# A change to a kernel

A Trainium2 kernel in raw Bass. Each change is traced through the code before it is run; then its result is given, and at the end why.

## The inputs

From the reference program:

~~~python
kernel_name = 'mk_xattn_seq_d2_seqx_r8_897d04'
~~~

The reference program's inputs, by name, type and shape:

~~~text
x: float32 [64, 64, 256]
ctx_2048: float32 [64, 64, 256]
mask_1x1xSxS2_fc1: float32 [1, 1, 64, 64]
mask_Bx1xSxS2_ff1: float32 [64, 1, 64, 64]
mask_BxS2_bf1: bool [64, 64]
L0_xattn_ln1_s: float32 [256]
L0_xattn_ln1_b: float32 [256]
L0_xattn_w_qkv: float32 [256, 768]
L0_xattn_b_qkv: float32 [768]
L0_xattn_w_ao: float32 [256, 256]
L0_xattn_b_ao: float32 [256]
L0_xattn_ln2_s: float32 [256]
L0_xattn_ln2_b: float32 [256]
L0_xattn_w_q: float32 [256, 256]
L0_xattn_b_q: float32 [256]
L0_xattn_w_kv: float32 [256, 512]
L0_xattn_b_kv: float32 [512]
L0_xattn_w_co: float32 [256, 256]
L0_xattn_b_co: float32 [256]
L0_xattn_ln3_s: float32 [256]
L0_xattn_ln3_b: float32 [256]
L0_xattn_w1: float32 [256, 1024]
L0_xattn_b1: float32 [1024]
L0_xattn_w2: float32 [1024, 256]
L0_xattn_b2: float32 [256]
L1_xattn_Wq: float32 [256, 256]
L1_xattn_Wk: float32 [256, 256]
L1_xattn_Wv: float32 [256, 256]
L1_xattn_Wo: float32 [256, 256]
L1_xattn_ln_gamma: float32 [256]
L1_xattn_ln_beta: float32 [256]
L1_xattn_gate: float32 [1]
~~~

## The kernel

This version passes the check below. Parts that the changes do not touch are left out, as marked.

~~~python
from contextlib import ExitStack
import concourse.bass as bass
from concourse import mybir
F32 = mybir.dt.float32
F32R = mybir.dt.float32r
U8 = mybir.dt.uint8
ALU = mybir.AluOpType
ACT = mybir.ActivationFunctionType
AX = mybir.AxisListType
NB, S, H = 64, 64, 256
NH = 16
HD = H // NH
FF = 4 * H
P = 128
TILE = P // S
T = 2
UB = T * TILE
TOK = UB * S
U = NB // UB
KC = H // P
R = 4
BL = 4
NPAIR = NH // 2
HALVES = 2
VW = HD + 1
BANK = 512
EPS = 1e-5
OFF = 10000.0
FAR = 1e30
STAGES = "PABMC"
LAG = {s: n for n, s in enumerate(STAGES)}
FIRST = len(STAGES)
TAIL = len(STAGES) - 1
PJ = ["C.xT", "C.K", "A.zT", "C.Q", "B.V", "M.zT", "B.zT", "B.K", "B.Q", "M.H1", "M.H0", "M.H2", "A.K",
      "A.Q", "M.H3", "A.V", "C.OT", "M.cT", "M.Y0", "C.AO", "B.OT", "M.V", "B.AO", "A.OT", "M.Y1", "A.AO"]
PJ_BANKS = 4
S_USES = ["S_C", "S_B", "T_C", "S_A", "T_B", "T_A"]
ATT = "CBA"
GELU = 4
def unit(stage, i):
    return i - LAG[stage]
def active(stage, i):
    return not isinstance(i, int) or 0 <= unit(stage, i) < U
def starts(stage, i):
    return isinstance(i, int) and unit(stage, i) == 0
def pj_bank(name):
    return PJ.index(name) % PJ_BANKS
def pj_uses(b):
    return PJ[b::PJ_BANKS]
def pj_use(name, i):
    names = pj_uses(pj_bank(name))
    if isinstance(i, int):
        return sum(active(n[0], j) for j in range(i) for n in names) + sum(
            active(n[0], i) for n in names[:names.index(name) + 1])
    return pj_use(name, FIRST) + (i - FIRST) * len(names)
def score_use_before(use, i):
    k = S_USES.index(use)
    if not isinstance(i, int):
        n = S_USES[k - 1]
        return (n, unit(n[2], i) + 1) if k else (n, unit(n[2], i))
    done = [(n, unit(n[2], j) + 1) for j in range(i) for n in S_USES if active(n[2], j)]
    done += [(n, unit(n[2], i) + 1) for n in S_USES[:k] if active(n[2], i)]
    return done[-1] if done else None
def value_use(a, i):
    return ("M.V", i - 1) if a == "C" else (f"{a}.V", i)
def before(a, i):
    if not isinstance(i, int):
        n = ATT.index(a)
        return (ATT[n - 1], unit(ATT[n - 1], i) + 1) if n else (ATT[-1], unit(ATT[-1], i))
    done = [(x, unit(x, j) + 1) for j in range(i) for x in ATT if active(x, j)]
    done += [(x, unit(x, i) + 1) for x in ATT[:ATT.index(a)] if active(x, i)]
    return done[-1] if done else None
def build(nc, d, out):
    ctx = ExitStack()
    with ctx:
        def sb(name, shape, dt=F32):
            return ctx.enter_context(nc.sbuf_tensor(name, shape, dt))
        def ps(name):
            return ctx.enter_context(nc.psum_tensor(name, [P, BANK], F32))
        def sem(name):
            return ctx.enter_context(nc.semaphore(name))
        WCOLS = {"A_qkv": (3 * H, KC), "A_o": (H, KC), "B_q": (H, KC), "B_kv": (2 * H, KC),
# ... lines 83 to 92 left out
        BQ, BK, BV, BH = {"A": 0, "B": 6}, {"A": 2, "B": 20, "C": 16}, {"A": 4, "B": 22, "C": 18}, 8
# ... lines 94 to 103 left out
        z = {"A": sb("z_A", [P, T, H]), "B": sb("z_B", [P, T, H]), "M": sb("z_M", [P, T, H]),
             "C": ctx_c}
# ... lines 106 to 123 left out
        OP = {"A.zT": op["zT_A"], "M.cT": op["cT_C"], "B.zT": op["zT_B"],
              "B.cT": op["cT_B"], "C.xT": op["xT_C"], "M.zT": op["zT_M"],
              "A.OT": op["oT_AC"], "B.OT": op["oT_B"], "C.OT": op["oT_AC"]}
        q2 = sb("q2", [P, KC, UB, 2, S])
        k2 = sb("k2", [P, KC, UB, 2, S])
        vz = {a: sb(f"vz_{a}", [P, T, 2, NPAIR, VW]) for a in "ABC"}
        prob = {"B": sb("prob_B", [P, R, BL, TILE * S]),
                "A": sb("prob_AC", [P, R, BL, TILE * S])}
# ... lines 132 to 138 left out
        s_banks = ctx.enter_context(nc.psum_tensor("s_bank", [P, R, BANK], F32))
# ... lines 140 to 143 left out
        carried, setup_hi, setup_lo = sem("carried"), sem("setup_hi"), sem("setup_lo")
        bias_sum, bias_done, gate_done, masks_done = (sem(n) for n in ("bias_sum", "bias_done", "gate_done", "masks_done"))
        exponents_set, ones_set = sem("exponents_set"), sem("ones_set")
        x_in_s, ctxb_s, ctxc_s, maskb_s, maskc_s = (sem(n) for n in ("x_in_s", "ctxb_s", "ctxc_s", "maskb_s", "maskc_s"))
# ... lines 148 to 172 left out
        LN = {"A": 0, "B": 1, "M": 2, "C": 3}
        LN_STAGE = {"A": "P", "B": "B", "M": "B", "C": "M"}
# ... lines 175 to 180 left out
        def rows(name):
            return d[name].rearrange("(k p) c -> p k c", p=P)
        def flat(t):
            return t.rearrange("p a b c -> p (a b c)")
        bufA, bufB, bufM = flat(prob["A"][:, :, :, :]), flat(prob["B"][:, :, :, :]), flat(g[:, :, :, :])
        bufx, bufy = (t[:, :, :].rearrange("p a b -> p (a b)") for t in (x3, y))
        BATCHES = [[("A_qkv", "A", bufA, 0), ("A_o", None, bufA, 6 * H)],
# ... lines 188 to 196 left out
        def pieces_until(batch):
            return sum(len(b) for b in BATCHES[:batch + 1])
        def row_scale(scaled, k):
            return gate_t[:, 0:1] if scaled == "gate" else lnvec[:, LN[scaled], 0, k:k + 1]
        def of_tile(m, a, r):
            t = r // HALVES
            m = m[:, :, :] if a == "A" else m[:, t * TILE:(t + 1) * TILE, :]
            return m.rearrange("p b k -> p (b k)").unsqueeze(1).broadcast_to([P, BL, TILE * S])
        CARRY = {"A": (pj_bank("A.zT") + 1) % PJ_BANKS, "B": pj_bank("A.OT"),
                 "C": min(set(range(PJ_BANKS)) - {pj_bank("A.OT"), pj_bank("A.AO")})}
        block = ctx.enter_context(nc.Block())
        FEATURE = {"A.Q": ("A.zT", "A_qkv", 0), "A.K": ("A.zT", "A_qkv", H),
# ... lines 209 to 211 left out
        TOKEN = {"A.V": ("A.zT", "A_qkv", 2 * H), "B.V": ("B.cT", "B_kv", H), "M.V": ("M.cT", "C_v", 0),
                 "A.AO": ("A.OT", "A_o", 0), "B.AO": ("B.OT", "B_o", 0), "C.AO": ("C.OT", "C_o", 0)}
        def run(eng, body, first, last):
            for i in range(first, last + 1):
                body(i)
        LAST = U - 1 + TAIL
        @block.sync
        def _(sp):
            def rest(dst, src):
                sp.dma_start(dst, src).then_inc(rest_in, 16)
            def load(batch):
                for b, name, scaled, dst, kc in pieces:
                    if b == batch:
                        sp.dma_start(dst, rows("w_" + name)).then_inc(weights_in[batch], 16)
            def value(x):
                return x if isinstance(x, int) else sp.snap(x)
            def tokens_in(i):
                if active("P", i):
                    u = unit("P", i)
                    if not isinstance(i, int) or u:
                        sp.wait_ge(ln_done["A"], u)
                        sp.wait_ge(xb_done["A"], u)
                    sp.dma_start(x_in[:, :, :], x_d[i]).then_inc(x_in_s, 16)
# ... lines 235 to 278 left out
        def _(pe):
            def carry_shifts(batches, bank):
                for batch, name, scaled, w, kc in pieces:
                    if batch not in batches or scaled not in LN:
                        continue
                    pe.wait_ge(weights_in[batch], 16 * len(BATCHES[batch]))
                    shift = lnvec[:, LN[scaled], 1, :]
                    cols = WCOLS[name][0]
                    at = {"A_qkv": 0, "B_q": 6, "M_1": 8, "C_k": 16, "C_v": 18}[name]
                    for m in range(cols // P):
                        for k in range(KC):
                            last = nc.tensor.matmul(pj[bank][:, at + m:at + m + 1], w[:, k, m * P:(m + 1) * P],
                                                    shift[:, k:k + 1], start=(k == 0), stop=(k == KC - 1))
                last.then_inc(carried, 1)
            def wait_weights(batch):
                pe.wait_ge(setup_lo, pieces_until(batch))
            def claim(name, i):
                n = pj_use(name, i) - 1
                if not isinstance(n, int) or n:
                    pe.wait_ge(pj_free[pj_bank(name)], n)
                return pj[pj_bank(name)]
            def turn(name, src, i):
                bank = claim(name, i)
                for k in range(KC):
                    for t in range(T):
                        at = k * TOK + t * P
                        last = nc.tensor.transpose(bank[:, at:at + P], src[:, t, k * P:(k + 1) * P], ident[:, :])
                last.then_inc(pj_full[pj_bank(name)], 1)
            def parts(x, w):
                return ((x[0], w_hi[w]), (x[1], w_hi[w]), (x[0], w_lo[w]))
            def feature_major(name, i):
                src, w, col = FEATURE[name]
                j = i - 1 if (name, src) == ("C.K", "M.cT") else i
                if src == "B.cT":
                    pe.wait_ge(ctx_low, unit("B", i) + 1)
                else:
                    pe.wait_ge(pj_free[pj_bank(src)], pj_use(src, j))
                bank = claim(name, i)
                for m in range(2):
                    n = 0
# ... lines 319 to 325 left out
            def token_major(name, i):
                src, w, col = TOKEN[name]
                if src == "B.cT":
                    pe.wait_ge(ctx_low, unit("B", i) + 1)
                else:
                    pe.wait_ge(pj_free[pj_bank(src)], pj_use(src, i))
                bank = claim(name, i)
                for t in range(T):
                    n = 0
                    for k in range(KC):
                        for x, wt in parts(OP[src], w):
                            last = nc.tensor.matmul(bank[:, t * H:(t + 1) * H], x[:, k, t * P:(t + 1) * P],
                                                    wt[:, k, col:col + H],
                                                    start=(n == 0), stop=(n == 3 * KC - 1))
                            n += 1
                last.then_inc(pj_full[pj_bank(name)], 1)
            def mlp_out(t, part, i):
                u = unit("M", i)
                pe.wait_ge(h_lo_done, GELU * u + GELU // 2 * (part + 1))
                bank = pj[pj_bank(f"M.Y{t}")] if part else claim(f"M.Y{t}", i)
                for k in range(part * FF // P // 2, (part + 1) * FF // P // 2):
                    for n, (x, wt) in enumerate(((h_hi, w_hi["M_2"]), (h_lo, w_hi["M_2"]), (h_hi, w_lo["M_2"]))):
                        last = nc.tensor.matmul(bank[:, 0:H], x[:, k, t * P:(t + 1) * P],
                                                wt[:, k, :], start=(k == 0 and n == 0),
                                                stop=(k == FF // P - 1 and n == 2))
                if part:
                    last.then_inc(pj_full[pj_bank(f"M.Y{t}")], 1)
            def wait_score_banks(use, i, r):
                if b := score_use_before(use, i):
                    if b[0][0] == "S":
                        pe.wait_ge(masked[b[0][2]], R * (b[1] - 1) + r + 1)
                    else:
                        pe.wait_ge(normed[b[0][2]], T * (b[1] - 1) + r // HALVES + 1)
            def scores(a, t, i):
                if t == 0:
                    for name in (f"{a}.Q", f"{a}.K"):
                        pe.wait_ge(pj_free[pj_bank(name)], pj_use(name, i))
                wait_score_banks(f"S_{a}", i, HALVES * (t + 1) - 1)
                for c in range(KC):
                    for b2 in range(TILE):
                        for half in range(HALVES):
                            rows_ = slice(half * S, (half + 1) * S)
                            bank = s_bank[t * HALVES + half].rearrange(
                                "p (c s b k) -> p c s b k", c=KC, s=2, b=TILE)
                            mm = nc.tensor.matmul(bank[:, c, :, b2, :],
                                                  q2[rows_, c, t * TILE + b2].rearrange("p e q -> p (e q)"),
                                                  k2[rows_, c, t * TILE + b2], start=True, stop=True)
                            if (c, b2) == (KC - 1, TILE - 1):
                                mm.then_inc(scored[a], 1)
            def turn_probs(a, r, i):
                wait_score_banks(f"T_{a}", i, r)
                pe.wait_ge(shifted[a], R * unit(a, i) + r + 1)
                for n in range(BL):
                    last = nc.tensor.transpose(s_bank[r][:, n * P:(n + 1) * P], prob[a][:, r, n, :], ident[:, :])
                last.then_inc(turned[a], 1)
            def values(a, t, i):
                u = unit(a, i)
                if t == 0:
                    name, j = value_use(a, i)
                    pe.wait_ge(pj_free[pj_bank(name)], pj_use(name, j))
                pe.wait_ge(turned_in[a], R * u + HALVES * (t + 1))
                pe.wait_ge(const_in, 16)
                for m in range(NPAIR):
                    half, n = divmod(m, BL)
                    for e in range(2):
                        for b2 in range(TILE):
                            rows_ = slice(b2 * S, (b2 + 1) * S)
                            mm = nc.tensor.matmul(
                                s_banks[e * S:(e + 1) * S, t * HALVES + b2, m * VW:(m + 1) * VW],
                                prob[a][rows_, t * HALVES + half, n, e * S:(e + 1) * S],
                                vz[a][rows_, t, e, m, :], start=True, stop=True)
                            if (m, e) == (NPAIR - 1, 1):
                                mm.then_inc(summed[a], 1)
            def turn_out(a, i):
                name = f"{a}.OT"
                pe.wait_ge(normed[a], T * (unit(a, i) + 1))
                bank = claim(name, i)
                for b in range(UB):
                    last = nc.tensor.transpose(bank[:, b * P:(b + 1) * P],
                                               o[a][:, b].rearrange("p m f -> p (m f)"), ident[:, :])
                last.then_inc(pj_full[pj_bank(name)], 1)
            def body(i):
                if starts("B", i):
                    pe.wait_ge(bias_done, 3)
                if active("C", i):
                    pe.wait_ge(tokens["M"], T * (unit("C", i) + 1))
                    turn("C.xT", x3, i)
                    feature_major("C.K", i)
                if active("A", i):
                    pe.wait_ge(ln_done["A"], unit("A", i) + 1)
                    turn("A.zT", z["A"], i)
                if active("C", i):
                    feature_major("C.Q", i)
                if active("B", i):
                    if starts("B", i):
                        wait_weights(1)
                    token_major("B.V", i)
                if active("C", i):
                    scores("C", 0, i)
                if active("M", i):
                    pe.wait_ge(ln_done["M"], unit("M", i) + 1)
                    turn("M.zT", z["M"], i)
                if active("C", i):
                    scores("C", 1, i)
                if active("B", i):
                    pe.wait_ge(ln_done["B"], unit("B", i) + 1)
                    turn("B.zT", z["B"], i)
                    feature_major("B.K", i)
                    feature_major("B.Q", i)
                if active("M", i):
                    if starts("M", i):
                        wait_weights(2)
                    feature_major("M.H1", i)
                    feature_major("M.H0", i)
                if active("B", i):
                    scores("B", 0, i)
                if active("M", i):
                    feature_major("M.H2", i)
                if active("B", i):
                    scores("B", 1, i)
                if active("C", i):
                    turn_probs("C", 0, i)
                if active("A", i):
                    if starts("A", i):
                        wait_weights(0)
                        pe.wait_ge(bias_done, 1)
                    feature_major("A.K", i)
                if active("C", i):
                    turn_probs("C", 1, i)
                    turn_probs("C", 2, i)
                    turn_probs("C", 3, i)
                if active("A", i):
                    feature_major("A.Q", i)
                if active("C", i):
                    values("C", 0, i)
                    values("C", 1, i)
                if active("M", i):
                    feature_major("M.H3", i)
                if active("A", i):
                    token_major("A.V", i)
                if active("C", i):
                    turn_out("C", i)
                if active("A", i):
                    scores("A", 0, i)
                    scores("A", 1, i)
                if active("M", i):
                    pe.wait_ge(ln_done["C"], unit("M", i) + 1)
                    turn("M.cT", ctx_c, i)
                    if starts("M", i):
                        wait_weights(4)
                    mlp_out(0, 0, i)
                if active("B", i):
                    turn_probs("B", 0, i)
                    turn_probs("B", 1, i)
                if active("C", i):
                    token_major("C.AO", i)
                if active("B", i):
                    turn_probs("B", 2, i)
                    turn_probs("B", 3, i)
                    values("B", 0, i)
                    values("B", 1, i)
                if active("M", i):
                    mlp_out(0, 1, i)
                if active("B", i):
                    turn_out("B", i)
                if active("A", i):
                    turn_probs("A", 0, i)
                    turn_probs("A", 1, i)
                if active("M", i):
                    token_major("M.V", i)
                if active("A", i):
                    turn_probs("A", 2, i)
                    turn_probs("A", 3, i)
                    values("A", 0, i)
                    values("A", 1, i)
                if active("B", i):
                    token_major("B.AO", i)
                if active("A", i):
                    if starts("A", i):
                        claim("A.OT", i)
                        carry_shifts((1, 2), CARRY["B"])
                        pe.wait_ge(bias_done, 2)
                    turn_out("A", i)
                    if starts("A", i):
                        carry_shifts((3,), CARRY["C"])
                if active("M", i):
                    mlp_out(1, 0, i)
                    mlp_out(1, 1, i)
                if active("A", i):
                    token_major("A.AO", i)
            pe.wait_ge(const_in, 16)
            carry_shifts((0,), CARRY["A"])
            run(pe, body, 1, LAST)
        @block.scalar
        def _(act):
            act.wait_ge(const_in, 16)
            def high_weights(batches):
                for batch, name, scaled, w, kc in pieces:
                    if batch not in batches:
                        continue
                    act.wait_ge(weights_in[batch], 16 * len(BATCHES[batch]))
                    if scaled:
                        for k in range(kc):
                            last = nc.scalar.activation(w_hi[name][:, k, :], w[:, k, :], ACT.Copy,
                                                        scale=row_scale(scaled, k))
                    else:
                        last = nc.scalar.activation(w_hi[name][:, :, :], w, ACT.Copy)
                    last.then_inc(setup_hi, 1)
            high_weights((0,))
            act.wait_ge(rest_in, REST)
            nc.scalar.activation(gate_t[:, :], gate[:, :], ACT.Tanh).then_inc(gate_done, 1)
            act.wait_ge(gate_done, 1)
            def high_part(name, i, used_by=None, bias_cols=None):
                if used_by and (not isinstance(i, int) or pj_use(used_by[0], used_by[1])):
                    act.wait_ge(pj_full[pj_bank(used_by[0])], pj_use(used_by[0], used_by[1]))
                act.wait_ge(pj_full[pj_bank(name)], pj_use(name, i))
                bank = pj[pj_bank(name)]
                hi = OP[name][0]
                if bias_cols is None:
                    last = nc.scalar.activation(hi[:, :, :].rearrange("p k t -> p (k t)"), bank[:, :], ACT.Copy)
                else:
                    turned_o = bank[:, :].rearrange("p (b e q) -> p e b q", b=UB, e=2)
                    for e in range(KC):
                        last = nc.scalar.activation(hi[:, e, :].rearrange("p (b q) -> p b q", b=UB), turned_o[:, e],
                                                    ACT.Identity, bias=bias[:, bias_cols + e:bias_cols + e + 1])
                last.then_inc(hi_done[name], 1)
            def high_ctx(i):
                u = unit("B", i)
                if u:
                    act.wait_ge(pj_full[pj_bank("B.K")], pj_use("B.K", i - 1))
                act.wait_ge(ctxb_s, 16 * (u + 1))
                nc.scalar.activation(OP["B.cT"][0][:, :, :], ctx_b[:, :, :], ACT.Copy).then_inc(hi_done["B.cT"], 1)
            def wait_scores_before(a, i):
                if b := before(a, i):
                    act.wait_ge(scored[b[0]], R * b[1])
            def queries(a, i):
                name = f"{a}.Q"
                act.wait_ge(pj_full[pj_bank(name)], pj_use(name, i))
                q_all = pj[pj_bank(name)][:, :].rearrange("p (m b q) -> p m b q", m=KC, b=UB)
                for e in range(2):
                    if a == "C":
                        last = nc.scalar.activation(q2[:, :, :, e, :], q_all, ACT.Copy, scale=qscale[:, e:e + 1])
                    else:
                        for m in range(KC):
                            last = nc.scalar.activation(q2[:, m, :, e, :], q_all[:, m], ACT.Identity,
                                                        bias=qbias[:, "AB".index(a), e, m:m + 1],
                                                        scale=qscale[:, e:e + 1])
                last.then_inc(pj_free[pj_bank(name)], 1)
            def keys(a, i):
                name = f"{a}.K"
                wait_scores_before(a, i)
                act.wait_ge(pj_full[pj_bank(name)], pj_use(name, i))
                k_all = pj[pj_bank(name)][:, :].rearrange("p (m b k) -> p m b k", m=KC, b=UB)
                for s in range(2):
                    for m in range(KC):
                        last = nc.scalar.activation(k2[:, m, :, s, :], k_all[:, m], ACT.Identity,
                                                    bias=kbias[:, "ABC".index(a), s, m:m + 1],
                                                    scale=parity[:, 2 + s:3 + s])
                last.then_inc(pj_free[pj_bank(name)], 1)
            def exps(a, r, i):
                act.wait_ge(turned[a], R * unit(a, i) + r + 1)
                nc.scalar.activation(prob[a][:, r, :, :].rearrange("p n k -> p (n k)"), s_bank[r][:, :],
                                     ACT.Exp).then_inc(turned_in[a], 1)
            def normalised(l, src, i):
                u, n = unit(LN_STAGE[l], i), LN[l]
                act.wait_ge(ln_shift[l], u + 1)
                for t in range(T):
                    last = nc.scalar.activation(z[l][:, t, :], src[:, t, :], ACT.Identity,
                                                bias=mrstd[:, n, t:t + 1], scale=rstd[:, n, t:t + 1])
                last.then_inc(ln_done[l], 1)
            def gelus(m, i):
                name = f"M.H{m}"
                u = unit("M", i)
                act.wait_ge(pj_full[pj_bank(name)], pj_use(name, i))
                if not isinstance(i, int) or u:
                    act.wait_ge(h_lo_done, GELU * (u - 1) + m + 1)
                bank = pj[pj_bank(name)]
                for k in range(2):
                    c = BH + 2 * m + k
                    last = nc.scalar.activation(g[:, m, k, :], bank[:, k * TOK:(k + 1) * TOK],
                                                ACT.Gelu_apprx_tanh, bias=bias[:, c:c + 1])
                last.then_inc(pj_free[pj_bank(name)], 1)
            def body(i):
                if active("B", i):
                    high_ctx(i)
                if active("C", i):
                    high_part("C.xT", i, ("C.Q", i - 1))
                    keys("C", i)
                    queries("C", i)
                if active("A", i):
                    high_part("A.zT", i, ("A.V", i - 1))
                if active("B", i):
                    normalised("B", x1, i)
                if active("M", i):
                    high_part("M.zT", i, ("M.H3", i - 1))
                if active("B", i):
                    high_part("B.zT", i, ("B.Q", i - 1))
                    keys("B", i)
                    queries("B", i)
                if active("M", i):
                    if starts("M", i):
                        act.wait_ge(setup_lo, pieces_until(4))
                    gelus(0, i)
                    gelus(1, i)
                    gelus(2, i)
                if active("C", i):
                    exps("C", 0, i)
                if active("M", i):
                    normalised("C", ctx_c, i)
                if active("C", i):
                    exps("C", 1, i)
                    exps("C", 2, i)
                    exps("C", 3, i)
                if active("A", i):
                    keys("A", i)
                    queries("A", i)
                if active("M", i):
                    gelus(3, i)
                if active("C", i):
                    high_part("C.OT", i, ("A.AO", i - 1), BV["C"])
                if active("M", i):
                    high_part("M.cT", i, ("C.K", i))
                if active("B", i):
                    exps("B", 0, i)
                    exps("B", 1, i)
                    exps("B", 2, i)
                    exps("B", 3, i)
                    if starts("B", i):
                        high_weights((4,))
                    high_part("B.OT", i, ("B.AO", i - 1), BV["B"])
                if active("P", i):
                    normalised("A", x_in, i)
                if active("A", i):
                    exps("A", 0, i)
                    exps("A", 1, i)
                    exps("A", 2, i)
                    exps("A", 3, i)
                    if starts("A", i):
                        high_weights((1, 2))
                    high_part("A.OT", i, ("C.AO", i), BV["A"])
                    if starts("A", i):
                        high_weights((3,))
# ... lines 668 to 671 left out
        def _(dve):
# ... lines 673 to 678 left out
            def low_weights(batch):
                for n, (b, name, scaled, w, kc) in enumerate(pieces):
                    if b != batch:
                        continue
                    dve.wait_ge(setup_hi, n + 1)
                    hi = w_hi[name][:, :, :].bitcast(F32)
                    if scaled:
                        for k in range(kc):
                            last = nc.vector.scalar_tensor_tensor(w_lo[name][:, k, :], w[:, k, :], row_scale(scaled, k),
                                                                  hi[:, k, :], ALU.mult, ALU.subtract)
                    else:
                        last = nc.vector.tensor_tensor(w_lo[name][:, :, :], w, hi, ALU.subtract)
                    last.then_inc(setup_lo, 1)
            def finish_biases(stage, done):
                dve.wait_ge(carried, done)
                c0, c1 = {"A": (0, 6), "B": (6, 16), "C": (16, 20)}[stage]
                bank = pj[CARRY[stage]]
                nc.vector.tensor_tensor(bias[:, c0:c1], bank[:, c0:c1], bias_in[:, c0:c1], ALU.add).then_inc(bias_sum, 1)
                if stage == "A":
                    nc.vector.tensor_copy(bias[:, 20:24], bias_in[:, 20:24]).then_inc(bias_sum, 1)
                dve.wait_ge(bias_sum, done + 1)
                for e in range(2):
                    if stage != "C":
                        nc.vector.tensor_scalar(qbias[:, "AB".index(stage), e, :], bias[:, BQ[stage]:BQ[stage] + KC],
                                                qscale[:, e:e + 1], None, ALU.mult)
                    last = nc.vector.tensor_scalar(kbias[:, "ABC".index(stage), e, :], bias[:, BK[stage]:BK[stage] + KC],
                                                   parity[:, 2 + e:3 + e], None, ALU.mult)
                last.then_inc(bias_done, 1)
            def low_part(name, i, bias_cols=None):
                dve.wait_ge(hi_done[name], unit(name[0], i) + 1)
                bank = pj[pj_bank(name)]
                hi, lo = OP[name]
                hi = hi[:, :, :].bitcast(F32)
                if bias_cols is None:
                    last = nc.vector.tensor_tensor(lo[:, :, :].rearrange("p k t -> p (k t)"), bank[:, :],
                                                   hi.rearrange("p k t -> p (k t)"), ALU.subtract)
                else:
                    turned_o = bank[:, :].rearrange("p (b e q) -> p e b q", b=UB, e=2)
                    for e in range(KC):
                        last = nc.vector.scalar_tensor_tensor(
                            lo[:, e, :].rearrange("p (b q) -> p b q", b=UB), turned_o[:, e],
                            bias[:, bias_cols + e:bias_cols + e + 1],
                            hi[:, e, :].rearrange("p (b q) -> p b q", b=UB), ALU.add, ALU.subtract)
                last.then_inc(pj_free[pj_bank(name)], 1)
            def low_ctx(i):
                dve.wait_ge(hi_done["B.cT"], unit("B", i) + 1)
                hi, lo = OP["B.cT"]
                nc.vector.tensor_tensor(lo[:, :, :], ctx_b[:, :, :], hi[:, :, :].bitcast(F32),
                                        ALU.subtract).then_inc(ctx_low, 1)
            def value_rows(a, name, i):
                dve.wait_ge(pj_full[pj_bank(name)], pj_use(name, i))
                dst = vz[a][:, :, :, :, :].rearrange("p t e m v -> p (t e m) v")[:, :, 0:HD]
                nc.vector.tensor_copy(dst, pj[pj_bank(name)][:, :].rearrange("p (n f) -> p n f", f=HD)).then_inc(
                    pj_free[pj_bank(name)], 1)
            def mask_scores(a, r, i):
                dve.wait_ge(scored[a], R * unit(a, i) + r + 1)
                m, f = {"A": (maskA, ALU.mult), "B": (maskB, ALU.mult), "C": (maskC_off, ALU.add)}[a]
                nc.vector.tensor_tensor(prob[a][:, r, :, :], s_bank[r][:, :].rearrange("p (n k) -> p n k", n=BL),
                                        of_tile(m, a, r), f).then_inc(masked[a], 1)
            def row_max(a, r, i):
                dve.wait_ge((masked if a == "C" else offset)[a], R * unit(a, i) + r + 1)
                nc.vector.tensor_reduce(rmax[a][:, r, :], prob[a][:, r, :, :].rearrange("p n (b k) -> p (n b) k", b=TILE),
                                        AX.X, ALU.max).then_inc(maxed[a], 1)
            def normalise(a, t, i):
                u = unit(a, i)
                dve.wait_ge(summed[a], TILE * (T * u + t + 1))
                sums = s_banks[:, t * HALVES:(t + 1) * HALVES, 0:NPAIR * VW].rearrange(
                    "p b (m v) -> p b m v", v=VW)
                nc.vector.reciprocal(rden[a][:, t, :, :], sums[:, :, :, HD]).then_inc(inverted[a], 1)
                dve.wait_ge(inverted[a], T * u + t + 1)
                nc.vector.tensor_tensor(
                    o[a][:, t * TILE:(t + 1) * TILE, :, :], sums[:, :, :, 0:HD],
                    rden[a][:, t, :, :].unsqueeze(3).broadcast_to([P, TILE, NPAIR, HD]),
                    ALU.mult).then_inc(normed[a], 1)
            def tokens_out(stage, bank_use, dst, residual, i):
                dve.wait_ge(pj_full[pj_bank(bank_use)], pj_use(bank_use, i))
                nc.vector.tensor_tensor(dst[:, :, :].rearrange("p t c -> p (t c)"), pj[pj_bank(bank_use)][:, :],
                                        residual[:, :, :].rearrange("p t c -> p (t c)"),
                                        ALU.add).then_inc(tokens[stage], 1)
            def mlp_tokens(t, i):
                name = f"M.Y{t}"
                dve.wait_ge(pj_full[pj_bank(name)], pj_use(name, i))
                nc.vector.tensor_tensor(x3[:, t, :], pj[pj_bank(name)][:, 0:H], xb["M"][:, t, :],
                                        ALU.add).then_inc(tokens["M"], 1)
                dve.wait_ge(tokens["M"], T * unit("M", i) + t + 1)
                free(name)
            def moments(l, src, u):
                n = LN[l]
                for t in range(T):
                    last = nc.vector.bn_stats(stats[:, n, t, :], src[:, t, :])
                last.then_inc(ln_stats[l], 1)
                if u:
                    dve.wait_ge(ln_shift[l], u)
                dve.wait_ge(ln_stats[l], u + 1)
                for t in range(T):
                    last = nc.vector.bn_aggr(mv[:, n, t, :], stats[:, n, t, :])
                last.then_inc(ln_aggr[l], 1)
                dve.wait_ge(ln_aggr[l], u + 1)
                nc.vector.tensor_scalar(mean_neg[:, n, :], mv[:, n, :, 0], -1.0, None, ALU.mult)
                nc.vector.tensor_scalar(var_eps[:, n, :], mv[:, n, :, 1], EPS, None, ALU.add).then_inc(ln_mv[l], 1)
            def body(i):
                if active("A", i):
                    if starts("A", i):
                        dve.wait_ge(rest_in, REST)
                        nc.vector.tensor_scalar(maskA_off[:, :, :], maskA[:, :, :], 1.0, OFF, ALU.subtract,
                                                ALU.mult).then_inc(masks_done, 1)
                        dve.wait_ge(gate_done, 1)
                        low_weights(0)
                        finish_biases("A", 1)
                if active("C", i):
                    low_part("C.xT", i)
                if active("B", i):
                    low_ctx(i)
                    dve.wait_ge(tokens["A"], unit("B", i) + 1)
                    moments("B", x1, unit("B", i))
                    value_rows("B", "B.V", i)
                if active("A", i):
                    low_part("A.zT", i)
                if active("C", i):
                    dve.wait_ge(maskc_off_s, unit("C", i) + 1)
                    mask_scores("C", 0, i)
                    mask_scores("C", 1, i)
                if active("M", i):
                    low_part("M.zT", i)
                if active("C", i):
                    mask_scores("C", 2, i)
                if active("B", i):
                    low_part("B.zT", i)
                    if starts("B", i):
                        low_weights(2)
                        low_weights(3)
                if active("M", i):
                    if starts("M", i):
                        low_weights(4)
                if active("B", i):
                    dve.wait_ge(maskb_s, 32 * (unit("B", i) + 1))
                    if unit("B", i):
                        dve.wait_ge(offset["B"], R * unit("B", i))
                    nc.vector.tensor_scalar(maskB_off[:, :, :], maskB[:, :, :], 1.0, OFF, ALU.subtract,
                                            ALU.mult).then_inc(maskb_off_s, 1)
                if active("C", i):
                    row_max("C", 0, i)
                    mask_scores("C", 3, i)
                    row_max("C", 1, i)
                    row_max("C", 2, i)
                    row_max("C", 3, i)
                if active("M", i):
                    dve.wait_ge(ctxc_s, 16 * (unit("M", i) + 1))
                    moments("C", ctx_c, unit("M", i))
                if active("B", i):
                    dve.wait_ge(maskb_s, 32 * (unit("B", i) + 1))
                    mask_scores("B", 0, i)
                    mask_scores("B", 1, i)
                if active("M", i):
                    dve.wait_ge(maskc_s, 16 * (unit("M", i) + 1))
                    nc.vector.tensor_scalar(maskC_off[:, :, :], maskC[:, :, :], 1.0, FAR, ALU.subtract,
                                            ALU.mult).then_inc(maskc_off_s, 1)
                if active("B", i):
                    mask_scores("B", 2, i)
                    mask_scores("B", 3, i)
                    row_max("B", 0, i)
                if active("P", i):
                    dve.wait_ge(x_in_s, 16 * (unit("P", i) + 1))
                    moments("A", x_in, unit("P", i))
                if active("M", i):
                    high_h(0, i)
                    high_h(1, i)
                if active("B", i):
                    row_max("B", 1, i)
                    row_max("B", 2, i)
                    row_max("B", 3, i)
                if active("C", i):
                    normalise("C", 0, i)
                if active("M", i):
                    high_h(2, i)
                if active("C", i):
                    normalise("C", 1, i)
                if active("M", i):
                    high_h(3, i)
                if active("C", i):
                    low_part("C.OT", i, BV["C"])
                if active("A", i):
                    mask_scores("A", 0, i)
                    value_rows("A", "A.V", i)
                    mask_scores("A", 1, i)
                    mask_scores("A", 2, i)
                    row_max("A", 0, i)
                    mask_scores("A", 3, i)
                if active("B", i):
                    normalise("B", 0, i)
                if active("A", i):
                    row_max("A", 1, i)
                if active("B", i):
                    normalise("B", 1, i)
                if active("M", i):
                    low_part("M.cT", i)
                if active("A", i):
                    row_max("A", 2, i)
                    row_max("A", 3, i)
                    if starts("A", i):
                        finish_biases("B", 2)
                if active("B", i):
                    low_part("B.OT", i, BV["B"])
                if active("C", i):
                    if unit("C", i):
                        dve.wait_ge(stored, 16 * unit("C", i))
                    tokens_out("C", "C.AO", y, x3, i)
                    dve.wait_ge(tokens["C"], unit("C", i) + 1)
                    free("C.AO")
                if active("M", i):
                    dve.wait_ge(xb_done["M"], unit("M", i) + 1)
                    mlp_tokens(0, i)
                if active("A", i):
                    normalise("A", 0, i)
                    normalise("A", 1, i)
                if active("M", i):
                    value_rows("C", "M.V", i)
                if active("B", i):
                    dve.wait_ge(xb_done["B"], unit("B", i) + 1)
                    if unit("B", i):
                        dve.wait_ge(xb_done["M"], unit("B", i))
                        dve.wait_ge(ln_done["M"], unit("B", i))
                    tokens_out("B", "B.AO", x2, xb["B"], i)
                    dve.wait_ge(tokens["B"], unit("B", i) + 1)
                    free("B.AO")
                    moments("M", x2, unit("B", i))
                if active("A", i):
                    low_part("A.OT", i, BV["A"])
                    if starts("A", i):
                        low_weights(1)
                        finish_biases("C", 3)
                if active("M", i):
                    mlp_tokens(1, i)
                if active("A", i):
                    dve.wait_ge(xb_done["A"], unit("A", i) + 1)
                    if unit("A", i):
                        dve.wait_ge(xb_done["B"], unit("A", i))
                        dve.wait_ge(ln_done["B"], unit("A", i))
                    tokens_out("A", "A.AO", x1, xb["A"], i)
                    dve.wait_ge(tokens["A"], unit("A", i) + 1)
                    free("A.AO")
            def free(name):
                nc.vector.nop().then_inc(pj_free[pj_bank(name)], 1)
            def high_h(m, i):
                u = unit("M", i)
                if not isinstance(i, int) or u:
                    dve.wait_ge(pj_full[pj_bank("M.Y1")], pj_use("M.Y1", i - 1))
                dve.wait_ge(pj_free[pj_bank(f"M.H{m}")], pj_use(f"M.H{m}", i))
                nc.vector.tensor_copy(h_hi[:, 2 * m:2 * m + 2, :], g[:, m, :, :]).then_inc(h_hi_done, 1)
            run(dve, body, 0, LAST)
        @block.gpsimd
        def _(pool):
            nc.gpsimd.memset(half[:, :], -0.5).then_inc(exponents_set, 1)
            pool.wait_ge(exponents_set, 1)
            def rstds(l, i, stage):
                n, u = LN[l], unit(stage, i)
                if u:
                    pool.wait_ge(ln_done[l], u)
                pool.wait_ge(ln_mv[l], u + 1)
                nc.gpsimd.tensor_tensor(rstd[:, n, :], var_eps[:, n, :], half[:, :], ALU.pow).then_inc(ln_rstd[l], 1)
                pool.wait_ge(ln_rstd[l], u + 1)
                nc.gpsimd.tensor_tensor(mrstd[:, n, :], mean_neg[:, n, :], rstd[:, n, :],
                                        ALU.mult).then_inc(ln_shift[l], 1)
            def residual(stage, src, k, u):
                nc.gpsimd.tensor_tensor(xb[stage][:, :, :], src[:, :, :],
                                        brow[:, k, :].unsqueeze(1).broadcast_to([P, T, H]),
                                        ALU.add).then_inc(xb_done[stage], 1)
            def add_offset(a, r, i):
                pool.wait_ge(masked[a], R * unit(a, i) + r + 1)
                p3 = prob[a][:, r, :, :]
                nc.gpsimd.tensor_tensor(p3, p3, of_tile(maskA_off if a == "A" else maskB_off, a, r),
                                        ALU.add).then_inc(offset[a], 1)
            def shift(a, r, i):
                pool.wait_ge(maxed[a], R * unit(a, i) + r + 1)
                p3 = prob[a][:, r, :, :].rearrange("p n (b k) -> p (n b) k", b=TILE)
                nc.gpsimd.tensor_tensor(p3, p3, rmax[a][:, r, :].unsqueeze(2).broadcast_to(
                    [P, BL * TILE, S]), ALU.subtract).then_inc(shifted[a], 1)
            def low_h(m, i):
                u = unit("M", i)
                pool.wait_ge(h_hi_done, GELU * u + m + 1)
                nc.gpsimd.tensor_tensor(h_lo[:, 2 * m:2 * m + 2, :], g[:, m, :, :],
                                        h_hi[:, 2 * m:2 * m + 2, :].bitcast(F32), ALU.subtract).then_inc(h_lo_done, 1)
            def body(i):
                if active("A", i):
                    if starts("A", i):
                        pool.wait_ge(rest_in, REST)
                        pool.wait_ge(masks_done, 2)
                if active("B", i):
                    rstds("B", i, "B")
                    residual("B", x1, 1, unit("B", i))
                if active("A", i):
                    residual("A", x_in, 0, unit("A", i))
                if active("C", i):
                    shift("C", 0, i)
                    shift("C", 1, i)
                    shift("C", 2, i)
                if active("M", i):
                    rstds("C", i, "M")
                if active("C", i):
                    shift("C", 3, i)
                if active("B", i):
                    pool.wait_ge(maskb_off_s, unit("B", i) + 1)
                    add_offset("B", 0, i)
                    add_offset("B", 1, i)
                    add_offset("B", 2, i)
                    add_offset("B", 3, i)
                    shift("B", 0, i)
                if active("M", i):
                    low_h(0, i)
                if active("B", i):
                    shift("B", 1, i)
                    shift("B", 2, i)
                if active("P", i):
                    rstds("A", i, "P")
                if active("B", i):
                    shift("B", 3, i)
                if active("M", i):
                    low_h(1, i)
                    low_h(2, i)
                    low_h(3, i)
                if active("A", i):
                    add_offset("A", 0, i)
                    add_offset("A", 1, i)
                    shift("A", 0, i)
                    add_offset("A", 2, i)
                    add_offset("A", 3, i)
                    shift("A", 1, i)
                    shift("A", 2, i)
                    shift("A", 3, i)
                if active("B", i):
                    rstds("M", i, "B")
                    if active("M", i):
                        pool.wait_ge(tokens["M"], T * (unit("M", i) + 1))
                    residual("M", x2, 2, unit("B", i))
            run(pool, body, 0, LAST)
CONST_COLS = [P, 4, 8 * KC, 24]
REST = 16 * (1 + 2 + 1)
def kernel(**inputs):
    import numpy as np
    import concourse.bacc as bacc
    from concourse.bass_utils import run_bass_kernel_spmd
    a = {k: np.asarray(v) for k, v in inputs.items()}
    L0, L1 = "L0_xattn_", "L1_xattn_"
    def by_parity(w):
        v = w.reshape(KC, HALVES, 2, 2, HD, *w.shape[1:])
        return v.transpose(3, 1, 0, 2, 4, *range(5, v.ndim)).reshape(w.shape)
    def columns(vectors):
        return np.concatenate(vectors).reshape(-1, P).T
    feature = np.arange(P)
    arrays = {
        "x": a["x"], "ctx_2048": a["ctx_2048"],
        "ctx_features": a["ctx_2048"].reshape(U, TOK, KC, P).transpose(0, 2, 3, 1), "mask_1x1xSxS2_fc1": a["mask_1x1xSxS2_fc1"],
        "mask_Bx1xSxS2_ff1": a["mask_Bx1xSxS2_ff1"], "mask_BxS2_bf1": a["mask_BxS2_bf1"],
        "constants": np.concatenate([
            np.eye(P, dtype=np.float32),
            np.stack([feature // n % 2 == e for n in (HD, 2 * HD) for e in range(2)], 1).astype(np.float32),
            columns([a[L0 + "ln1_s"], a[L0 + "ln1_b"], a[L0 + "ln2_s"], a[L0 + "ln2_b"],
                     a[L0 + "ln3_s"], a[L0 + "ln3_b"], a[L1 + "ln_gamma"], a[L1 + "ln_beta"]]),
            columns([a[L0 + "b_qkv"][:2 * H], by_parity(a[L0 + "b_qkv"][2 * H:]), a[L0 + "b_q"],
                     a[L0 + "b1"], np.zeros(2 * H, np.float32),
                     a[L0 + "b_kv"][:H], by_parity(a[L0 + "b_kv"][H:])])], 1),
        "rows": np.concatenate([a[L0 + "b_ao"], a[L0 + "b_co"], a[L0 + "b2"]])[None],
        "w_A_qkv": np.concatenate([a[L0 + "w_qkv"][:, :2 * H], by_parity(a[L0 + "w_qkv"][:, 2 * H:].T).T], 1),
        "w_A_o": by_parity(a[L0 + "w_ao"]),
        "w_B_q": a[L0 + "w_q"],
        "w_B_kv": np.concatenate([a[L0 + "w_kv"][:, :H], by_parity(a[L0 + "w_kv"][:, H:].T).T], 1),
        "w_B_o": by_parity(a[L0 + "w_co"]),
        "w_M_1": a[L0 + "w1"], "w_M_2": a[L0 + "w2"],
        "w_C_q": a[L1 + "Wq"].T, "w_C_k": a[L1 + "Wk"].T, "w_C_v": by_parity(a[L1 + "Wv"]).T,
        "w_C_o": by_parity(a[L1 + "Wo"].T),
    }
    arrays[L1 + "gate"] = a[L1 + "gate"]
    nc = bacc.Bacc("TRN2", target_bir_lowering=False, num_devices=1)
    arrays = {k: np.ascontiguousarray(v) for k, v in arrays.items()}
    d = {k: nc.dram_tensor("in_" + k, v.shape, mybir.dt.from_np(v.dtype), kind="ExternalInput").ap()
         for k, v in arrays.items()}
    out = nc.dram_tensor("out", (NB, S, H), F32, kind="ExternalOutput").ap()
    build(nc, d, out)
    r = run_bass_kernel_spmd(nc, [{"in_" + k: v for k, v in arrays.items()}], core_ids=[0])
    return r.results[0]["out"]
~~~

## The check

Each version is built for the chip and then run in the instruction-level simulator with its race detector on. The run must end, and the outputs must be finite and agree with the reference within bounds. A version can fail by a data race, a semaphore race, a deadlock, NaN or inf, wrong values, a read of memory that it has not written, or a refusal by the build. The simulator fills memory that was never written with NaN and refuses most reads of bytes that still belong to an earlier tile.

## Change 1, to the kernel above

~~~diff
--- before.py
+++ after.py
@@ -489,6 +489,9 @@
                 if active("B", i):
                     turn_out("B", i)
                 if active("A", i):
+                    if starts("A", i):
+                        claim("A.OT", i)
+                        carry_shifts((1, 2), CARRY["B"])
                     turn_probs("A", 0, i)
                     turn_probs("A", 1, i)
                 if active("M", i):
@@ -501,18 +504,15 @@
                 if active("B", i):
                     token_major("B.AO", i)
                 if active("A", i):
-                    if starts("A", i):
-                        claim("A.OT", i)
-                        carry_shifts((1, 2), CARRY["B"])
-                        pe.wait_ge(bias_done, 2)
                     turn_out("A", i)
-                    if starts("A", i):
-                        carry_shifts((3,), CARRY["C"])
                 if active("M", i):
                     mlp_out(1, 0, i)
                     mlp_out(1, 1, i)
                 if active("A", i):
                     token_major("A.AO", i)
+                    if starts("A", i):
+                        pe.wait_ge(bias_done, 2)
+                        carry_shifts((3,), CARRY["C"])
             pe.wait_ge(const_in, 16)
             carry_shifts((0,), CARRY["A"])
             run(pe, body, 1, LAST)
@@ -906,7 +906,6 @@
                     low_part("A.OT", i, BV["A"])
                     if starts("A", i):
                         low_weights(1)
-                        finish_biases("C", 3)
                 if active("M", i):
                     mlp_tokens(1, i)
                 if active("A", i):
@@ -917,6 +916,8 @@
                     tokens_out("A", "A.AO", x1, xb["A"], i)
                     dve.wait_ge(tokens["A"], unit("A", i) + 1)
                     free("A.AO")
+                    if starts("A", i):
+                        finish_biases("C", 3)
             def free(name):
                 nc.vector.nop().then_inc(pj_free[pj_bank(name)], 1)
             def high_h(m, i):
~~~

### Trace

1. Hunks in order.
 - PE, before `turn_probs("A", 0, i)`: adds the start-only `claim("A.OT", i)` and `carry_shifts((1, 2), CARRY["B"])`.
 - PE, around `turn_out("A", i)`: removes that pair with `pe.wait_ge(bias_done, 2)`, and removes `carry_shifts((3,), CARRY["C"])`. After `token_major("A.AO", i)` the wait and carry 3 reappear.
 - DVE: `finish_biases("C", 3)` leaves its place after `low_weights(1)`.
 - DVE: it returns after `free("A.AO")`.
 Touched: PSUM carry banks, `bias`, `qbias`, `kbias`; semaphores `carried`, `bias_sum`, `bias_done`, `weights_in`, `pj_free`.

2. Banks. A.OT has index 23, bank 3; A.AO has index 25, bank 1; A.zT has index 2, bank 2. So `CARRY` is A: 3, B: 3, C: 0. `starts("A", i)` holds at i = 1 only; there B, M and C are inactive, so on PE only A stages run.

3. Is bank 3 free for the earlier carry? At i = 1 its users are A.V and A.OT. `pj_use("A.OT", 1)` is 2, so `claim` waits for `pj_free[3] >= 1`, which `value_rows("A", "A.V", i)` increments after its read. The stage-A carry in this bank was read before `bias_done` reached 1, which PE awaited before A.K. The bank is free.

4. Does anything write bank 3 between the carry and A.OT? `turn_probs` and `values` write the score banks `s_bank`/`s_banks`. No other PJ use of bank 3 is active at i = 1.

5. Main suspicion: `turn_out("A", 1)` now overwrites columns 6 to 15 of bank 3 without `bias_done >= 2`. Can that precede the DVE read in `finish_biases("B", 2)`? `turn_out` waits for `normed["A"] >= 2`. On DVE, `finish_biases("B", 2)` stands after `row_max("A", 3, i)` and before `normalise("A", 0, i)`. Its bank read carries `.then_inc(bias_sum, 1)`, then `dve.wait_ge(bias_sum, 3)`: stage A gave 2, stage B gives 1, so 3 needs exactly that read complete. Both `normed` increments come from instructions issued after that wait. The Trainium skill says engine-attached increments fire on completion, so the chain read, `bias_sum`, `normalise`, `normed`, PE is ordered by semaphores. The removed wait was redundant for this bank.

6. Carry 3 in bank 0. Its only i = 1 user is A.K, evacuated by `keys`; `scores("A", 0, i)` waits for that `pj_free`. M.Y1, B.V and C.OT are not active then. Next writer is B.V at i = 2, whose claim asks only `pj_free[0] >= 1`. Could it overrun the DVE read? The i = 2 body opens with `pe.wait_ge(bias_done, 3)`, incremented by the last instruction of `finish_biases("C", 3)`, after the bank read was awaited through `bias_sum >= 4`. Closed there.

7. Cycles at the end of i = 1. PE: turn_out, A.AO, wait `bias_done >= 2`, carry 3. DVE: `low_part("A.OT")`, `low_weights(1)`, `tokens_out("A")`, `free`, then `carried >= 3`. A.AO needs the A.OT release, which precedes; `tokens_out` needs A.AO and `xb_done["A"]`, produced early by Pool. `bias_done` 2 comes earlier on DVE. No mutual wait: the two moves match each other, whereas an unmoved `finish_biases` would also have met an unmoved `carried`.

8. Cycle for carry (1, 2): DVE waits `carried >= 2` after the row maxima. PE now needs only `pj_free[3]` and `weights_in[1]`, `weights_in[2]`; `value_rows` for A.V precedes. `claim` is called again in `turn_out` with the same threshold, harmlessly.

9. What lets SP issue batches 1 to 3, and in which buffers they lie, is in lines left out. A load of batch 1 or 2 gated on A's values would stall, and a load of 3 guarded only by `carried` could lose an implied order. No printed line shows either. High parts of 1 and 2 are taken together on ACT, while 3 is taken separately later; prob B and g are not used at i = 1.

10. Staging reuse at i = 2: DVE passes `carried >= 3` before its i = 2 mask writes, so carry 3 has finished reading raw weights. `kbias` for C is consumed at i = 4, and `kbias`, `qbias` for B after PE's `bias_done >= 3`. `bias_sum` and `carried` each still rise in the same stage order.

11. Weighing. Operands keep their shapes and memories. The riskiest access is A.OT's transpose over bank 3 after the stage-B carry; `dve.wait_ge(bias_sum, done + 1)` followed by `normalise` closes it. The remaining doubt is the unseen load gating. The forecast is a pass.

Verdict before the run: it passes the check (chance of passing: 80 in 100).

### Result

The version passed the check. It also gave the right result on a Trainium2 chip.

## Why change 1 passed

A near version failed with a data race:

~~~text
PsumBankConflict: PSUM bank conflict (core 0): DVE READ(pj3) and the earlier PE WRITE(pj3) both use PSUM bank 7, partitions 0-31, and nothing orders them: the earlier instruction is PE instruction #71 and engine DVE is only synchronized with PE instructions through #59.
Prior Instruction I-386 :  PE Matmult out=[dt.float32@pj3_set+7:[[512, 128], [1, 1]]] in=[dt.float32@consts_set+138:[[172, 128], [1, 1]], dt.float32@prob_B_set+128:[[2048, 128], [1, 128]]] start_tensor_calc=True stop_tensor_calc=False tile_size=(128, 128) tile_position=(0, 0) 
[cut]
~~~

From that version to this one:

~~~diff
--- before.py
+++ after.py
@@ -491,4 +491,5 @@
                 if active("A", i):
                     if starts("A", i):
+                        claim("A.OT", i)
                         carry_shifts((1, 2), CARRY["B"])
                     turn_probs("A", 0, i)
@@ -511,4 +512,5 @@
                     token_major("A.AO", i)
                     if starts("A", i):
+                        pe.wait_ge(bias_done, 2)
                         carry_shifts((3,), CARRY["C"])
             pe.wait_ge(const_in, 16)
~~~

Bank 3 is where the move could most easily have broken. Its users at i = 1 are A.V and then A.OT, and `carry_shifts((1, 2), CARRY["B"])` now writes it before `turn_probs("A", 0, i)`, when DVE may not yet have read A.V in `value_rows("A", "A.V", i)`. The moved `claim("A.OT", i)` closes this: `pj_use("A.OT", 1)` is 2, so PE waits for `pj_free[3] >= 1`, which that DVE copy increments on completing.

The near version lacked this claim. Its message names a PE matmul writing `pj3_set+7`, column 7, the second `B_q` shift column (`at` is 6, m = 1), and a DVE read of `pj3` that nothing orders against it. The cut message does not name the DVE instruction, but its numbers fit the A.V copy: counted in matmuls, #71 is the third of the carry, so #59 is the seventh of `scores("A", 0, i)`, the one that `mask_scores("A", 0, i)` waits for, and the A.V copy is the next DVE instruction. The other differing line, `pe.wait_ge(bias_done, 2)`, stands after that write on PE, before carry 3 in bank 0, so it cannot order this pair; no run isolates it.

The deciding rule comes from the code and the message: a PE write must be ordered after the earlier DVE read of the same bank and quadrant. The PSUM page adds that a TensorE write and a VectorE read in one bank and quadrant collide in hardware. The near version on a chip: not run.

The trace in hindsight. The forecast was right. Step 3 decided it: `claim` waits for `pj_free[3] >= 1` after the A.V read; recounted, 2 uses less 1 gives 1. One clause of step 9 is too wide: "prob B and g are not used at i = 1" holds for the B and M stages only, since the message shows the carry reading its weights from `prob_B_set` there. Step 11 ranked the A.OT transpose as "riskiest access", although the near version broke at the place closed in step 3. Step 5's chain holds on recount: `bias_sum` reaches 3 and `normed` reaches 2 only afterwards, so no `bias_done` wait is needed before `turn_out`. Step 9 rested on left-out SP lines; the pass, in the simulator and on a chip, settles its doubt about stalled loads for this version.

To carry over. When a PE write into a shared PSUM bank is moved earlier, check that the wait for the bank's previous reader moves with it and stands before the write, here the `claim` ahead of `carry_shifts`.
